# A change to a kernel

A Trainium2 kernel in Tile for eight cores. Each change is traced through the code before it is run; then its result is given, and at the end why.

## The inputs

From the reference program:

~~~python
kernel_name = 'mk_flamingo_gated_d1_seqx_r4_0ad9af'
~~~

The reference program's inputs, by name, type and shape, before any split over the cores:

~~~text
x: bfloat16 [64, 128, 256]
ctx_1024: bfloat16 [64, 128, 256]
g_xattn: bfloat16 [1]
g_ffn: bfloat16 [1]
L0_xattn_Wq: bfloat16 [256, 256]
L0_xattn_bq: bfloat16 [256]
L0_xattn_Wk: bfloat16 [256, 256]
L0_xattn_bk: bfloat16 [256]
L0_xattn_Wv: bfloat16 [256, 256]
L0_xattn_bv: bfloat16 [256]
L0_xattn_Wo: bfloat16 [256, 256]
L0_xattn_bo: bfloat16 [256]
L0_ffn_router_w1: bfloat16 [256, 128]
L0_ffn_router_w2: bfloat16 [128, 16]
L0_ffn_w1: bfloat16 [16, 256, 512]
L0_ffn_w2: bfloat16 [16, 256, 512]
L0_ffn_w3: bfloat16 [16, 512, 256]
~~~

## The kernel

This version passes the check below. Lines that stand in the diff are not repeated here, as marked.

~~~python
import numpy as np
import concourse.bass as bass
from concourse import mybir
from concourse.libnrt import PhysicalAddress, get_dma_mask_from_physical, logical_to_physical_core_id
BF = mybir.dt.bfloat16
FP16 = mybir.dt.float16
F32 = mybir.dt.float32
ACTF = mybir.ActivationFunctionType
OP = mybir.AluOpType
ET = mybir.EngineType
NB = 8
HB = 4
NE = 16
G = 2
GT = G * 128
CAP = 64
NEG = -3.0e38
def input_shard_spec():
    ax = ("core_a", "core_b", "hbm")
    return {"x": (ax, None, None), "ctx_1024": (ax, None, None)}
def _consts():
    t = np.arange(128, dtype=np.float64)
    inv = 1.0 / 10000.0 ** (np.arange(0, 16, 2) / 16.0)
    r = np.arange(128)
    rr = r % 32
    i = rr % 16
    ang = t[None, :] * inv[i % 8][:, None]
# ... lines 28 to 47 stand in the diff
        tc.sbuf_pool(name="const", bufs=1) as cp,
# ... lines 49 to 85 stand in the diff
        nc.sync.dma_start(out=rw2[:], in_=ins["L0_ffn_router_w2"][:, :])
        w1s, w2s, w3s = [], [], []
        for e in range(NE):
            a = wp.tile([128, 2, 512], BF, name=f"w1_{e}")
            b = wp.tile([128, 2, 512], BF, name=f"w2_{e}")
            c = wp.tile([128, 4, 256], BF, name=f"w3_{e}")
            nc.sync.dma_start(out=a[:], in_=ins["L0_ffn_w1"][e].rearrange("(c p) f -> p c f", p=128))
# ... lines 93 to 381 stand in the diff
                lg = arm.logical
                rank = lg % 8
                lg0 = (lg - rank) % 128
# ... lines 385 to 421 stand in the diff
~~~

## The check

Each version is built for the chip and then run in the instruction-level simulator with its race detector on. The run must end, and the outputs must be finite and agree with the reference within bounds. A version can fail by a data race, a semaphore race, a deadlock, NaN or inf, wrong values, a read of memory that it has not written, or a refusal by the build. The simulator fills memory that was never written with NaN and refuses most reads of bytes that still belong to an earlier tile. Tile gives a tile its slot at its first write; tiles of one tag take their slots in the order in which the code first writes them, while other ready work may be reordered; a deadlock over slots is found when the kernel is built.

## Change 1, to the kernel above

~~~diff
--- before.py
+++ after.py
@@ -28,20 +28,15 @@
     tab = np.where((rr < 16)[:, None], np.cos(ang), np.sin(ang))
     same = (r[:, None] // 32) == (r[None, :] // 32)
     m = same & ((r[:, None] % 16) == (r[None, :] % 16))
-    f = np.zeros((128, 2 * 128 + 1 + 128 * 1), np.float32)
-    f[:, 0:128] = tab * 0.25
-    f[:, 128:256] = tab
-    f[:, 256] = r
-    f[:, 257:385] = np.eye(128)
-    h = np.zeros((128, 128 + 128 + 64), np.float32)
-    h[:, 0:128] = m
-    h[:, 128:256] = np.arange(128)[None, :]
-    h[:, 256:320] = np.arange(1, 65)[None, :]
-    return f, h
+    e = np.eye(128, dtype=np.float32)
+    f = np.concatenate([tab, tab * 0.25, m], axis=1).astype(np.float32)
+    h = np.concatenate([np.broadcast_to(np.arange(128), (128, 128)), np.broadcast_to(np.arange(1, 65), (128, 64)), r[:, None]], axis=1).astype(np.float32)
+    return e, f, h
 def kernel(tc, ins, outs):
     nc = tc.nc
     out = outs[0]
-    fc, hc = _consts()
+    ec, fc, hc = _consts()
+    ec_d = nc.inline_tensor(ec, name="econst")
     fc_d = nc.inline_tensor(fc, name="fconst")
     hc_d = nc.inline_tensor(hc, name="hconst")
     with (
@@ -49,37 +44,49 @@
         tc.sbuf_pool(name="wts", bufs=1) as wp,
         tc.sbuf_pool(name="io", bufs=1) as iop,
         tc.sbuf_pool(name="work", bufs=2) as wk,
-        tc.psum_pool(name="psum", bufs=8) as pp,
+        tc.psum_pool(name="psum", bufs=2) as pp,
     ):
         apc = tc.sbuf_pool(name="attn", bufs=2)
         ap = apc.__enter__()
-        fpc = None
-        def ps(dt=F32):
+        BUFS = {"S": 4, "pj": 2, "ov": 2}
+        def ps(tag, dt=F32):
             n = 512 if dt == F32 else 1024
-            return pp.tile([128, n], dt, name="psb", tag="psb")
+            return pp.tile([128, n], dt, name="ps" + tag, tag=tag, bufs=BUFS[tag])
         x_sb = ap.tile([128, NB, 256], BF, name="x_sb", bufs=1)
         c_sb = ap.tile([128, NB, 256], BF, name="c_sb", bufs=1)
         xd, cd = ins["x"], ins["ctx_1024"]
-        wn = {}
-        fct = ap.tile([128, 385], F32, name="fct", bufs=1)
-        hct = ap.tile([128, 320], F32, name="hct", bufs=1)
-        nc.sync.dma_start(out=x_sb[:, 0:2], in_=xd[0:2].rearrange("b t d -> t b d"))
-        for nm in ("q", "k", "v", "o"):
-            w = ap.tile([128, 2, 256], BF, name=f"wn_{nm}", bufs=1)
-            wn[nm] = w
-            nc.scalar.dma_start(out=w[:], in_=ins[f"L0_xattn_W{nm}"][:, :].rearrange("(c p) d -> p c d", p=128))
-        nc.sync.dma_start(out=c_sb[:, 0:2], in_=cd[0:2].rearrange("b t d -> t b d"))
-        nc.sync.dma_start(out=fct[:], in_=fc_d[:, :])
-        nc.sync.dma_start(out=hct[:], in_=hc_d[:, :])
+        ect = ap.tile([128, 128], F32, name="ect", bufs=1)
+        fct = ap.tile([128, 384], F32, name="fct", bufs=1)
+        hct = ap.tile([128, 193], F32, name="hct", bufs=1)
+        wn = {nm: ap.tile([128, 2, 256], BF, name=f"wn_{nm}", bufs=1) for nm in "qkvo"}
         rows = ap.tile([1, 4, 256], BF, name="rows", bufs=1)
         gr = cp.tile([1, 2], BF, name="gr")
+        def ldx(q, dst, src, b):
+            q.dma_start(out=dst[:, b:b + G], in_=src[b:b + G].rearrange("b t d -> t b d"))
+        def ldw(q, nm):
+            q.dma_start(out=wn[nm][:], in_=ins[f"L0_xattn_W{nm}"][:, :].rearrange("(c p) d -> p c d", p=128))
+        nc.sync.dma_start(out=ect[:], in_=ec_d[:, :])
+        ldw(nc.scalar, "k")
+        ldx(nc.sync, x_sb, xd, 0)
+        ldw(nc.scalar, "q")
+        ldx(nc.sync, c_sb, cd, 0)
+        nc.scalar.dma_start(out=fct[:], in_=fc_d[:, :])
         for j, nm in enumerate(("bq", "bk", "bv", "bo")):
-            nc.scalar.dma_start(out=rows[:, j], in_=ins[f"L0_xattn_{nm}"][:].unsqueeze(0))
-        nc.scalar.dma_start(out=gr[:, 0:1], in_=ins["g_xattn"][:].unsqueeze(0))
-        nc.scalar.dma_start(out=gr[:, 1:2], in_=ins["g_ffn"][:].unsqueeze(0))
+            nc.gpsimd.dma_start(out=rows[:, j], in_=ins[f"L0_xattn_{nm}"][:].unsqueeze(0))
+        ones_r = cp.tile([1, 128], BF, name="ones_r")
+        nc.vector.memset(ones_r[:], 1.0)
+        nhalf = cp.tile([128, 2], F32, name="nhalf")
+        nc.vector.memset(nhalf[:], -0.5)
+        warm = cp.tile([1, 1], F32, name="warm")
+        nc.scalar.activation(warm[:], nhalf[0:1, 0:1], ACTF.Tanh)
+        ldw(nc.sync, "v")
+        ldw(nc.sync, "o")
+        nc.gpsimd.dma_start(out=gr[:, 0:1], in_=ins["g_xattn"][:].unsqueeze(0))
+        nc.gpsimd.dma_start(out=gr[:, 1:2], in_=ins["g_ffn"][:].unsqueeze(0))
         for b0 in (2, 4, 6):
-            nc.sync.dma_start(out=x_sb[:, b0:b0 + 2], in_=xd[b0:b0 + 2].rearrange("b t d -> t b d"))
-            nc.sync.dma_start(out=c_sb[:, b0:b0 + 2], in_=cd[b0:b0 + 2].rearrange("b t d -> t b d"))
+            ldx(nc.sync, x_sb, xd, b0)
+            ldx(nc.sync, c_sb, cd, b0)
+        nc.sync.dma_start(out=hct[:], in_=hc_d[:, :])
         rw1 = cp.tile([128, 2, 128], BF, name="rw1")
         nc.sync.dma_start(out=rw1[:], in_=ins["L0_ffn_router_w1"][:, :].rearrange("(c p) d -> p c d", p=128))
         rw2 = cp.tile([128, 16], BF, name="rw2")
@@ -93,289 +100,315 @@
             nc.sync.dma_start(out=b[:], in_=ins["L0_ffn_w2"][e].rearrange("(c p) f -> p c f", p=128))
             nc.sync.dma_start(out=c[:], in_=ins["L0_ffn_w3"][e].rearrange("(c p) d -> p c d", p=128))
             w1s.append(a); w2s.append(b); w3s.append(c)
-        tabq = fct[:, 0:128]
-        tabk = fct[:, 128:256]
-        pidx_t = cp.tile([128, 1], F32, name="pidx")
-        nc.vector.tensor_copy(pidx_t[:], fct[:, 256:257])
-        pidx = pidx_t[:]
-        identf = fct[:, 257:385]
+        tabk = fct[:, 0:128]
+        tabq = fct[:, 128:256]
+        pidx = hct[:, 192:193]
         ident = cp.tile([128, 128], BF, name="ident")
         identh = cp.tile([128, 128], FP16, name="identh")
         mt = cp.tile([128, 128], BF, name="mt")
         itok = cp.tile([128, 128], BF, name="itok")
         iotc = cp.tile([128, 64], BF, name="iotc")
-        nc.vector.tensor_copy(ident[:], identf)
-        nc.vector.tensor_copy(identh[:], identf)
-        nc.vector.tensor_copy(mt[:], hct[:, 0:128])
-        nc.vector.tensor_copy(itok[:], hct[:, 128:256])
-        nc.vector.tensor_copy(iotc[:], hct[:, 256:320])
-        ones_r = cp.tile([1, 128], BF, name="ones_r")
-        nc.gpsimd.memset(ones_r[:], 1.0)
-        nhalf = cp.tile([128, 1], F32, name="nhalf")
-        nc.gpsimd.memset(nhalf[:], -0.5)
-        ones64 = cp.tile([64, 128], F32, name="ones64")
-        nc.gpsimd.memset(ones64[:], 1.0)
-        v_all = ap.tile([128, 4, 16, 17], BF, name="v_all", bufs=1)
-        nc.gpsimd.memset(v_all[:, :, :, 16:17], 1.0)
-        rw2p = cp.tile([128, HB, 128], BF, name="rw2p")
-        nc.gpsimd.memset(rw2p[:], 0.0)
-        for b in range(HB):
-            nc.gpsimd.tensor_copy(rw2p[:, b, 16 * b:16 * b + 16], rw2[:])
+        nc.vector.tensor_copy(ident[:], ect[:])
+        nc.vector.tensor_copy(identh[:], ect[:])
+        nc.vector.tensor_copy(mt[:], fct[:, 256:384])
         def wtrans(nm):
-            t = ps(BF)
+            t = ps("S", BF)
             v = t[:, 0:512].rearrange("p (c e) -> p c e", c=2)
-            for ec in range(2):
+            for e2 in range(2):
                 for dc in range(2):
-                    nc.tensor.transpose(v[:, dc, ec * 128:(ec + 1) * 128], wn[nm][:, ec, dc * 128:(dc + 1) * 128], ident[:])
+                    nc.tensor.transpose(v[:, dc, e2 * 128:(e2 + 1) * 128], wn[nm][:, e2, dc * 128:(dc + 1) * 128], ident[:])
             return v
         waug = {}
-        for nm in ("q", "k"):
+        for nm in ("k", "q"):
             v = wtrans(nm).rearrange("p c (h i) -> p (c h) i", i=16)
             wa = cp.tile([128, 2, 512], BF, name=f"waug_{nm}")
             wv = wa[:].rearrange("p c (h i) -> p (c h) i", i=32)
             nc.vector.tensor_copy(wv[:, :, 0:16], v)
-            nc.vector.tensor_scalar(wv[:, :, 16:24], v[:, :, 8:16], -1.0, None, OP.mult)
+            nc.scalar.mul(wv[:, :, 16:24], v[:, :, 8:16], -1.0)
             nc.scalar.copy(wv[:, :, 24:32], v[:, :, 0:8])
             waug[nm] = wa
-        wvT = cp.tile([128, 2, 256], BF, name="wvT")
-        nc.vector.tensor_copy(wvT[:], wtrans("v"))
-        woT = cp.tile([128, 2, 256], BF, name="woT")
-        nc.vector.tensor_copy(woT[:], wtrans("o"))
         raug = ap.tile([1, 2, 512], BF, name="raug", bufs=1)
-        for j in range(2):
+        for j in (1, 0):
             rv = raug[:, j].rearrange("p (h i) -> p h i", i=32)
             sv = rows[:, j].rearrange("p (h i) -> p h i", i=16)
-            nc.vector.tensor_copy(rv[:, :, 0:16], sv)
-            nc.vector.tensor_scalar(rv[:, :, 16:24], sv[:, :, 8:16], -1.0, None, OP.mult)
-            nc.vector.tensor_copy(rv[:, :, 24:32], sv[:, :, 0:8])
-        bps = ps()
-        for j in range(2):
+            nc.gpsimd.tensor_copy(rv[:, :, 0:16], sv)
+            nc.gpsimd.tensor_scalar(rv[:, :, 16:24], sv[:, :, 8:16], -1.0, None, OP.mult)
+            nc.gpsimd.tensor_copy(rv[:, :, 24:32], sv[:, :, 0:8])
+        bps = ps("ov")
+        for j in (1, 0):
             for m in range(4):
                 nc.tensor.matmul(bps[:, 4 * j + m:4 * j + m + 1], lhsT=raug[:, j, m * 128:(m + 1) * 128], rhs=ones_r[:, 0:1], start=True, stop=True)
+        bcol = cp.tile([128, 12], F32, name="bcol")
+        nc.vector.tensor_copy(bcol[:, 0:8], bps[:, 0:8])
+        wvT = cp.tile([128, 2, 256], BF, name="wvT")
+        nc.scalar.copy(wvT[:], wtrans("v"))
+        woT = cp.tile([128, 2, 256], BF, name="woT")
+        nc.scalar.copy(woT[:], wtrans("o"))
+        bp2 = ps("ov")
         for c in range(2):
-            nc.tensor.matmul(bps[:, 8 + c:9 + c], lhsT=rows[:, 2, c * 128:(c + 1) * 128], rhs=ones_r[:, 0:1], start=True, stop=True)
-        nc.tensor.matmul(bps[:, 10:12], lhsT=ones_r[:], rhs=gr[:], start=True, stop=True)
-        bcol = cp.tile([128, 12], F32, name="bcol")
-        nc.vector.tensor_copy(bcol[:], bps[:, 0:12])
+            nc.tensor.matmul(bp2[:, 8 + c:9 + c], lhsT=rows[:, 2, c * 128:(c + 1) * 128], rhs=ones_r[:, 0:1], start=True, stop=True)
+        nc.tensor.matmul(bp2[:, 10:12], lhsT=ones_r[:], rhs=gr[:], start=True, stop=True)
+        nc.vector.tensor_copy(bcol[:, 8:12], bp2[:, 8:12])
         tg = cp.tile([128, 2], F32, name="tg")
         nc.scalar.activation(tg[:], bcol[:, 10:12], ACTF.Tanh)
         bvb = ap.tile([128, 2, 128], BF, name="bvb", bufs=1)
-        nc.vector.tensor_copy(bvb[:], bcol[:, 8:10].unsqueeze(2).broadcast_to([128, 2, 128]))
-        bop = ps()
-        for c in range(2):
-            nc.tensor.matmul(bop[:, 0:256], lhsT=bvb[:, c], rhs=woT[:, c], start=(c == 0), stop=False)
-        nc.tensor.matmul(bop[:, 0:256], lhsT=ones_r[:], rhs=rows[:, 3], start=False, stop=True)
+        nc.gpsimd.tensor_copy(bvb[:], bcol[:, 8:10].unsqueeze(2).broadcast_to([128, 2, 128]))
         tgbo = cp.tile([128, 256], F32, name="tgbo")
-        nc.vector.tensor_scalar(tgbo[:], bop[:, 0:256], tg[:, 0:1], None, OP.mult)
+        def late_consts():
+            bop = ps("ov")
+            for c in range(2):
+                nc.tensor.matmul(bop[:, 0:256], lhsT=bvb[:, c], rhs=woT[:, c], start=(c == 0), stop=False)
+            nc.tensor.matmul(bop[:, 0:256], lhsT=ones_r[:], rhs=rows[:, 3], start=False, stop=True)
+            nc.vector.tensor_scalar(tgbo[:], bop[:, 0:256], tg[:, 0:1], None, OP.mult)
+            nc.gpsimd.memset(v_all[:, :, :, 16:17], 1.0)
+        ones64 = cp.tile([64, 128], F32, name="ones64")
+        v_all = ap.tile([128, 4, 16, 17], BF, name="v_all", bufs=1)
+        rw2p = cp.tile([128, HB, 128], BF, name="rw2p")
+        def later_consts():
+            nc.gpsimd.tensor_copy(itok[:], hct[:, 0:128])
+            nc.gpsimd.tensor_copy(iotc[:], hct[:, 128:192])
+            nc.gpsimd.memset(ones64[:], 1.0)
+            nc.gpsimd.memset(rw2p[:], 0.0)
+            for b in range(HB):
+                nc.gpsimd.tensor_copy(rw2p[:, b, 16 * b:16 * b + 16], rw2[:])
         x1 = iop.tile([128, NB, 256], F32, name="x1")
         h16 = iop.tile([128, NB, 256], FP16, name="h16")
         zr = iop.tile([128, NB, 16], F32, name="zr")
-        def layernorm(dst, src, uid):
-            st = wk.tile([128, 6], F32, name="bst", tag="bst", bufs=4)
-            mv = wk.tile([128, 2], F32, name="bmv", tag="bmv", bufs=4)
-            rs = wk.tile([128, 1], F32, name="brs", tag="brs", bufs=4)
-            ve = wk.tile([128, 1], F32, name="bve", tag="bve", bufs=4)
-            nc.vector.bn_stats(st[:], src)
-            nc.vector.bn_aggr(mv[:], st[:])
-            nc.gpsimd.tensor_scalar(ve[:], mv[:, 1:2], 1e-5, None, OP.add)
-            nc.gpsimd.tensor_tensor(rs[:], ve[:], nhalf[:], OP.pow)
-            nc.vector.tensor_scalar(dst, src, mv[:, 0:1], rs[:], OP.subtract, OP.mult)
-        def attention(grp):
-            bs = list(range(grp * G, grp * G + G))
+        def lnstats(srcs):
+            n = len(srcs)
+            mv = wk.tile([128, 2, 2], F32, name="bmv", tag="bmv", bufs=4)
+            rs = wk.tile([128, 2], F32, name="brs", tag="brs", bufs=4)
+            ve = wk.tile([128, 2], F32, name="bve", tag="bve", bufs=4)
+            for j, src in enumerate(srcs):
+                st = wk.tile([128, 6], F32, name="bst", tag="bst", bufs=4)
+                nc.vector.bn_stats(st[:], src)
+                nc.vector.bn_aggr(mv[:, j], st[:])
+            nc.gpsimd.tensor_scalar(ve[:, 0:n], mv[:, 0:n, 1], 1e-5, None, OP.add)
+            nc.gpsimd.tensor_tensor(rs[:, 0:n], ve[:, 0:n], nhalf[:, 0:n], OP.pow)
+            return mv, rs
+        def proj(grp):
+            b0 = grp * G
             xnT = ap.tile([128, 2, G, 128], FP16, name="xnT", tag="xnT")
             cT = ap.tile([128, 2, G, 128], BF, name="cT", tag="cT")
-            for j, b in enumerate(bs):
+            tb = ps("pj", BF)
+            tbv = tb[:, 0:512].rearrange("p (c j t) -> p c j t", c=2, j=G)
+            for j in range(G):
+                for c in range(2):
+                    nc.tensor.transpose(tbv[:, c, j], c_sb[:, b0 + j, c * 128:(c + 1) * 128], ident[:])
+            nc.vector.tensor_copy(cT[:], tbv)
+            mv, rs = lnstats([x_sb[:, b0], x_sb[:, b0 + 1]])
+            t = ps("pj", FP16)
+            tv = t[:, 0:512].rearrange("p (c j t) -> p c j t", c=2, j=G)
+            for j in range(G):
                 xn = ap.tile([128, 256], FP16, name="xn", tag="xn")
-                layernorm(xn[:], x_sb[:, b], b)
-                t = ps(FP16)
-                tb = ps(BF)
+                eng = nc.vector if grp == 0 else nc.gpsimd
+                eng.tensor_scalar(xn[:], x_sb[:, b0 + j], mv[:, j, 0:1], rs[:, j:j + 1], OP.subtract, OP.mult)
                 for c in range(2):
-                    nc.tensor.transpose(t[:, c * 128:(c + 1) * 128], xn[:, c * 128:(c + 1) * 128], identh[:])
-                    nc.tensor.transpose(tb[:, c * 128:(c + 1) * 128], c_sb[:, b, c * 128:(c + 1) * 128], ident[:])
-                nc.scalar.copy(xnT[:, :, j], t[:, 0:256].rearrange("p (c t) -> p c t", c=2))
-                nc.scalar.copy(cT[:, :, j], tb[:, 0:256].rearrange("p (c t) -> p c t", c=2))
+                    nc.tensor.transpose(tv[:, c, j], xn[:, c * 128:(c + 1) * 128], identh[:])
+            nc.scalar.copy(xnT[:], tv)
             qab = ap.tile([128, 4, G, 128], BF, name="qab", tag="qab")
             kab = ap.tile([128, 4, G, 128], BF, name="kab", tag="kab", bufs=1)
             kr = ap.tile([128, 4, G, 128], BF, name="kr", tag="kr")
             for m in range(4):
                 for (nm, src, dst, tab, bc) in (("k", cT, kab, tabk, 4), ("q", xnT, qab, tabq, 0)):
-                    t = ps()
+                    t = ps("pj")
                     for c in range(2):
                         nc.tensor.matmul(t[:, 0:GT], lhsT=waug[nm][:, c, m * 128:(m + 1) * 128], rhs=src[:, c].rearrange("p b t -> p (b t)"), start=(c == 0), stop=(c == 1))
                     nc.vector.scalar_tensor_tensor(dst[:, m], t[:, 0:GT].rearrange("p (b t) -> p b t", b=G), bcol[:, bc + m:bc + m + 1], tab.unsqueeze(1).broadcast_to([128, G, 128]), OP.add, OP.mult)
-                t = ps()
-                nc.tensor.matmul(t[:, 0:GT], lhsT=mt[:], rhs=kab[:, m].rearrange("p b t -> p (b t)"), start=True, stop=True)
-                nc.scalar.copy(kr[:, m].rearrange("p b t -> p (b t)"), t[:, 0:GT])
-            for j, b in enumerate(bs):
-                t = ps()
+            for mm in range(2):
+                t = ps("pj")
+                nc.tensor.matmul(t[:], lhsT=mt[:], rhs=kab[:, 2 * mm:2 * mm + 2].rearrange("p m b t -> p (m b t)"), start=True, stop=True)
+                nc.scalar.copy(kr[:, 2 * mm:2 * mm + 2].rearrange("p m b t -> p (m b t)"), t[:])
+            t = ps("pj")
+            for j in range(G):
                 for c in range(2):
-                    nc.tensor.matmul(t[:, 0:256], lhsT=cT[:, c, j], rhs=wvT[:, c], start=(c == 0), stop=(c == 1))
-                nc.scalar.copy(v_all[:, b % 4, :, 0:16], t[:, 0:256].rearrange("p (h i) -> p h i", i=16))
-            for j, b in enumerate(bs):
-                pt = ap.tile([128, 4, 4, 128], BF, name="pt", tag="pt")
-                sb4 = [ps() for _ in range(4)]
+                    nc.tensor.matmul(t[:, j * 256:(j + 1) * 256], lhsT=cT[:, c, j], rhs=wvT[:, c], start=(c == 0), stop=(c == 1))
+            vb = (b0 % 4)
+            nc.scalar.copy(v_all[:, vb:vb + 2, :, 0:16], t[:].rearrange("p (b h i) -> p b h i", b=G, i=16))
+            return qab, kr
+        def scores(grp, j, qk):
+            qab, kr = qk
+            pt = ap.tile([128, 4, 4, 128], BF, name="pt", tag="pt")
+            sb4 = [ps("S") for _ in range(4)]
+            for m in range(4):
+                for g in range(4):
+                    nc.tensor.matmul(sb4[g][:, m * 128:(m + 1) * 128], lhsT=kr[32 * g:32 * g + 32, m, j], rhs=qab[32 * g:32 * g + 32, m, j], start=True, stop=True)
+            for g in range(4):
+                nc.scalar.activation(pt[:, g].rearrange("p m t -> p (m t)"), sb4[g][:], ACTF.Exp)
+            return pt
+        def scores_max(grp, j, qk):
+            qab, kr = qk
+            pt = ap.tile([128, 4, 4, 128], BF, name="pt", tag="pt")
+            for g in range(4):
+                s = ps("S")
                 for m in range(4):
-                    for g in range(4):
-                        nc.tensor.matmul(sb4[g][:, m * 128:(m + 1) * 128], lhsT=kr[32 * g:32 * g + 32, m, j], rhs=qab[32 * g:32 * g + 32, m, j], start=True, stop=True)
-                for g in range(4):
-                    nc.scalar.activation(pt[:, g].rearrange("p m t -> p (m t)"), sb4[g][:], ACTF.Exp)
-                av = ps()
-                for g in range(4):
-                    for m in range(4):
-                        hh = 4 * m + g
-                        nc.tensor.matmul(av[:, hh * 17:hh * 17 + 17], lhsT=pt[:, g, m], rhs=v_all[:, b % 4, hh], start=True, stop=True)
-                avv = av[:, 0:272].rearrange("p (h i) -> p h i", i=17)
-                nc.vector.reciprocal(zr[:, b].unsqueeze(2), avv[:, :, 16:17])
-                o = ap.tile([128, 256], BF, name="o", tag="o")
-                nc.vector.tensor_tensor(o[:].rearrange("p (h i) -> p h i", i=16), avv[:, :, 0:16], zr[:, b].unsqueeze(2).broadcast_to([128, 16, 16]), OP.mult)
-                tb = ps(BF)
-                for c in range(2):
-                    nc.tensor.transpose(tb[:, c * 128:(c + 1) * 128], o[:, c * 128:(c + 1) * 128], ident[:])
-                oT = ap.tile([128, 2, 128], BF, name="oT", tag="oT")
-                nc.scalar.copy(oT[:].rearrange("p c t -> p (c t)"), tb[:, 0:256])
-                xb = ap.tile([128, 256], F32, name="xb", tag="xb")
-                nc.gpsimd.tensor_tensor(xb[:], x_sb[:, b], tgbo[:], OP.add)
-                t = ps()
-                for c in range(2):
-                    nc.tensor.matmul(t[:, 0:256], lhsT=oT[:, c], rhs=woT[:, c], start=(c == 0), stop=(c == 1))
-                nc.vector.scalar_tensor_tensor(x1[:, b], t[:, 0:256], tg[:, 0:1], xb[:], OP.mult, OP.add)
-        def router(half):
-            bs = list(range(half * HB, half * HB + HB))
-            hT = ap.tile([128, 2, HB, 128], FP16, name="hT", tag="hT", bufs=1)
-            for j, b in enumerate(bs):
-                layernorm(h16[:, b], x1[:, b], b)
-                t = ps(FP16)
-                for c in range(2):
-                    nc.tensor.transpose(t[:, c * 128:(c + 1) * 128], h16[:, b, c * 128:(c + 1) * 128], identh[:])
-                nc.vector.tensor_copy(hT[:, :, j], t[:, 0:256].rearrange("p (c t) -> p c t", c=2))
-            t = ps()
+                    nc.tensor.matmul(s[:, m * 128:(m + 1) * 128], lhsT=qab[32 * g:32 * g + 32, m, j], rhs=kr[32 * g:32 * g + 32, m, j], start=True, stop=True)
+                mx = wk.tile([128, 4], F32, name="smx", tag="smx", bufs=1)
+                nc.vector.tensor_reduce(mx[:], s[:].rearrange("p (m k) -> p m k", m=4), mybir.AxisListType.X, OP.max)
+                nc.vector.tensor_scalar(mx[:], mx[:], -1.0, None, OP.mult)
+                p = ap.tile([128, 4, 128], BF, name="xb", tag="xb")
+                for m in range(4):
+                    nc.scalar.activation(p[:, m], s[:, m * 128:(m + 1) * 128], ACTF.Exp, bias=mx[:, m:m + 1])
+                t = ps("pj", BF)
+                for m in range(4):
+                    nc.tensor.transpose(t[:, m * 128:(m + 1) * 128], p[:, m], ident[:])
+                nc.scalar.copy(pt[:, g].rearrange("p m t -> p (m t)"), t[:, 0:512])
+            return pt
+        def av(b, pt):
+            a = ps("ov")
+            for g in range(4):
+                for m in range(4):
+                    hh = 4 * m + g
+                    nc.tensor.matmul(a[:, hh * 17:hh * 17 + 17], lhsT=pt[:, g, m], rhs=v_all[:, b % 4, hh], start=True, stop=True)
+            avv = a[:, 0:272].rearrange("p (h i) -> p h i", i=17)
+            nc.vector.reciprocal(zr[:, b].unsqueeze(2), avv[:, :, 16:17])
+            o = ap.tile([128, 256], BF, name="o", tag="o")
+            nc.vector.tensor_tensor(o[:].rearrange("p (h i) -> p h i", i=16), avv[:, :, 0:16], zr[:, b].unsqueeze(2).broadcast_to([128, 16, 16]), OP.mult)
+            return o
+        def oproj(b, o):
+            tb = ps("ov", BF)
+            for c in range(2):
+                nc.tensor.transpose(tb[:, c * 128:(c + 1) * 128], o[:, c * 128:(c + 1) * 128], ident[:])
+            oT = ap.tile([128, 2, 128], BF, name="oT", tag="oT")
+            nc.scalar.copy(oT[:].rearrange("p c t -> p (c t)"), tb[:, 0:256])
+            xb = ap.tile([128, 256], F32, name="xb", tag="xb")
+            nc.gpsimd.tensor_tensor(xb[:], x_sb[:, b], tgbo[:], OP.add)
+            t = ps("ov")
+            for c in range(2):
+                nc.tensor.matmul(t[:, 0:256], lhsT=oT[:, c], rhs=woT[:, c], start=(c == 0), stop=(c == 1))
+            nc.vector.scalar_tensor_tensor(x1[:, b], t[:, 0:256], tg[:, 0:1], xb[:], OP.mult, OP.add)
+        def hln(b, hT):
+            mv, rs = lnstats([x1[:, b]])
+            nc.vector.tensor_scalar(h16[:, b], x1[:, b], mv[:, 0, 0:1], rs[:, 0:1], OP.subtract, OP.mult)
+            t = ps("ov", FP16)
+            for c in range(2):
+                nc.tensor.transpose(t[:, c * 128:(c + 1) * 128], h16[:, b, c * 128:(c + 1) * 128], identh[:])
+            nc.vector.tensor_copy(hT[:, :, b % HB], t[:, 0:256].rearrange("p (c t) -> p c t", c=2))
+        def new_hT():
+            return ap.tile([128, 2, HB, 128], FP16, name="hT", tag="hT", bufs=1)
+        def router(hT):
+            t = ps("ov")
             for c in range(2):
                 nc.tensor.matmul(t[:], lhsT=rw1[:, c], rhs=hT[:, c].rearrange("p b t -> p (b t)"), start=(c == 0), stop=(c == 1))
-            th = ap.tile([128, 512], F32, name="th", tag="th", bufs=1)
-            nc.scalar.activation(th[:], t[:], ACTF.Tanh, scale=0.5)
-            r2 = th
-            nc.vector.scalar_tensor_tensor(r2[:], th[:], 1.0, t[:], OP.add, OP.mult)
+            r2 = ap.tile([128, 512], F32, name="r2", tag="r2", bufs=1)
+            nc.scalar.activation(r2[:], t[:], ACTF.Tanh, scale=0.5)
+            nc.vector.scalar_tensor_tensor(r2[:], r2[:], 1.0, t[:], OP.add, OP.mult)
             rh = ap.tile([128, HB, 128], BF, name="rh", tag="rh", bufs=1)
             rl = ap.tile([128, HB, 128], BF, name="rl", tag="rl", bufs=1)
             nc.vector.tensor_copy(rh[:].rearrange("p b t -> p (b t)"), r2[:])
-            nc.gpsimd.tensor_tensor(rl[:].rearrange("p b t -> p (b t)"), r2[:], rh[:].rearrange("p b t -> p (b t)"), OP.subtract)
-            lp = ps()
+            nc.vector.tensor_tensor(rl[:].rearrange("p b t -> p (b t)"), r2[:], rh[:].rearrange("p b t -> p (b t)"), OP.subtract)
+            lp = ps("ov")
             n = 0
-            for j in range(HB):
-                for rr in (rh, rl):
+            for rr in (rh, rl):
+                for j in range(HB):
                     nc.tensor.matmul(lp[:, 0:128], lhsT=rw2p[:, j], rhs=rr[:, j], start=(n == 0), stop=(n == 7))
                     n += 1
-            return lp
-        def topk(half, lp):
-            L = wk.tile([64, 128], F32, name="L", tag="L", bufs=1)
+            L = wk.tile([64, 128], F32, name="L", tag="L", bufs=2)
             nc.vector.tensor_copy(L[:], lp[0:64, 0:128])
+            return L
+        def topk(half, L, XT, iw):
             m8 = wk.tile([64, 8, 8], F32, name="m8", tag="m8", bufs=1)
+            sm = wk.tile([64, 8], F32, name="sm", tag="sm", bufs=1)
+            ex = wk.tile([64, 128], F32, name="ex", tag="ex", bufs=1)
             cur = L
             for r in range(8):
                 nc.vector.max(m8[:, r], cur[:])
+                if r == 0:
+                    nc.gpsimd.tensor_scalar(sm[:, 0:1], m8[:, 0, 0:1], -0.5, None, OP.mult)
+                    nc.scalar.activation(ex[:], L[:], ACTF.Exp, bias=sm[:, 0:1], scale=0.5, accum_out=sm[:, 1:2])
                 nx = wk.tile([64, 128], F32, name="tkw", tag="tkw")
                 nc.vector.match_replace(nx[:], m8[:, r], cur[:], NEG)
                 cur = nx
-            sm = wk.tile([64, 8], F32, name="sm", tag="sm", bufs=1)
-            nc.vector.tensor_scalar(sm[:, 0:1], m8[:, 0, 0:1], -0.5, None, OP.mult)
-            ex = wk.tile([64, 128], F32, name="ex", tag="ex", bufs=1)
-            nc.scalar.activation(ex[:], L[:], ACTF.Exp, bias=sm[:, 0:1], scale=0.5, accum_out=sm[:, 1:2])
             mask = wk.tile([64, 128], F32, name="mask", tag="mask", bufs=1)
             nc.vector.tensor_tensor(mask[:], cur[:], L[:], OP.not_equal)
+            cum = wk.tile([64, 128], F32, name="cum", tag="cum", bufs=1)
+            nc.vector.tensor_tensor_scan(cum[:], ones64[:], mask[:], 0.0, OP.mult, OP.add)
+            pw = wk.tile([64, 2, 128], BF, name="pw", tag="pw", bufs=1)
+            nc.vector.tensor_tensor(pw[:, 0], cum[:], mask[:], OP.mult)
+            tp = ps("pj", BF)
+            nc.tensor.transpose(tp[:, 0:64], pw[:, 0], ident[0:64, 0:64])
+            pT = wk.tile([128, NE, HB], BF, name="pT", tag="pT", bufs=1)
+            nc.vector.tensor_copy(pT[:], tp[:, 0:64].rearrange("p (b e) -> p e b", b=HB))
+            sel = wk.tile([128, NE, HB, CAP], BF, name="sel", tag="sel", bufs=1)
+            for ee in range(NE):
+                eng = nc.vector
+                eng.tensor_tensor(sel[:, ee], iotc[:].unsqueeze(1).broadcast_to([128, HB, CAP]), pT[:, ee].unsqueeze(2).broadcast_to([128, HB, CAP]), OP.is_equal)
             me = wk.tile([64, 128], F32, name="me", tag="me", bufs=1)
             nc.vector.scalar_tensor_tensor(me[:], ex[:], 1.0, mask[:], OP.mult, OP.mult, accum_out=sm[:, 2:3])
             nc.vector.scalar_tensor_tensor(sm[:, 3:4], sm[:, 1:2], 1e-9, sm[:, 2:3], OP.mult, OP.add)
             nc.vector.reciprocal(sm[:, 4:5], sm[:, 3:4])
-            pw = wk.tile([64, 2, 128], BF, name="pw", tag="pw", bufs=1)
             nc.vector.tensor_scalar(pw[:, 1], me[:], sm[:, 4:5], tg[0:64, 1:2], OP.mult, OP.mult)
-            cum = wk.tile([64, 128], F32, name="cum", tag="cum", bufs=1)
-            nc.vector.tensor_tensor_scan(cum[:], ones64[:], mask[:], 0.0, OP.mult, OP.add)
-            nc.vector.tensor_tensor(pw[:, 0], cum[:], mask[:], OP.mult)
-            tp = ps(BF)
-            for k in range(2):
-                nc.tensor.transpose(tp[:, 64 * k:64 * k + 64], pw[:, k], ident[0:64, 0:64])
-            pT = wk.tile([128, NE, HB], BF, name="pT", tag="pT", bufs=1)
-            nc.vector.tensor_copy(pT[:], tp[:, 0:64].rearrange("p (b e) -> p e b", b=HB))
-            RW = wk.tile([128, NE, 2, 4], BF, name="RW", tag="RW", bufs=1)
-            nc.vector.tensor_copy(RW[:, :, :, 0], pidx.unsqueeze(1).broadcast_to([128, NE, 2]))
-            nc.vector.tensor_copy(RW[:, :, :, 1:3], tp[:, 64:128].rearrange("p (bp b2 e) -> p e bp b2", b2=2, e=NE))
-            sel = wk.tile([128, NE, HB, CAP], BF, name="sel", tag="sel", bufs=1)
-            for e0 in range(0, NE, 2):
-                for ee in (e0, e0 + 1):
-                    nc.vector.tensor_tensor(sel[:, ee], iotc[:].unsqueeze(1).broadcast_to([128, HB, CAP]), pT[:, ee].unsqueeze(2).broadcast_to([128, HB, CAP]), OP.is_equal)
-            XT = [None] * NE
-            for e in range(NE):
-                XT[e] = wk.tile([128, 2, HB, CAP], FP16, name="XT", tag="XT", bufs=16)
             for eh in range(0, NE, 2):
                 for c in range(2):
-                    t = ps()
+                    t = ps("pj")
                     tv = t[:].rearrange("p (e b c) -> p e b c", e=2, b=HB)
                     for j in range(HB):
                         nc.tensor.matmul(tv[:, :, j], lhsT=h16[:, half * HB + j, c * 128:(c + 1) * 128], rhs=sel[:, eh:eh + 2, j], start=True, stop=True)
-                    for q in range(2):
-                        if q:
-                            nc.scalar.copy(XT[eh + q][:, c], tv[:, q])
-                        else:
-                            nc.vector.tensor_copy(XT[eh + q][:, c], tv[:, q])
-            ip = ps()
+                    if c:
+                        nc.scalar.copy(XT[:, eh:eh + 2, c], tv)
+                    else:
+                        nc.vector.tensor_copy(XT[:, eh:eh + 2, c], tv)
+            t2 = ps("pj", BF)
+            nc.tensor.transpose(t2[:, 0:64], pw[:, 1], ident[0:64, 0:64])
+            RW = wk.tile([128, NE, 2, 4], BF, name="RW", tag="RW", bufs=1)
+            nc.vector.tensor_copy(RW[:, :, :, 0], pidx.unsqueeze(1).broadcast_to([128, NE, 2]))
+            nc.vector.tensor_copy(RW[:, :, :, 1:3], t2[:, 0:64].rearrange("p (bp b2 e) -> p e bp b2", b2=2, e=NE))
+            ip = ps("pj")
             ipv = ip[:, 0:128].rearrange("p (j k) -> p j k", k=4)
             for e in range(NE):
                 for bp in range(2):
                     nc.tensor.matmul(ipv[:, 2 * e + bp, 0:3], lhsT=sel[:, e, 2 * bp:2 * bp + 2].rearrange("p b c -> p (b c)"), rhs=RW[:, e, bp, 0:3], start=True, stop=True)
-            iw = wk.tile([128, 2, 32], F32, name="iw", tag="iw", bufs=1)
             nc.vector.tensor_copy(iw[:, 0], ipv[:, :, 0])
             nc.vector.tensor_copy(iw[0:64, 1], ipv[0:64, :, 1])
             nc.vector.tensor_copy(iw[64:128, 1], ipv[64:128, :, 2])
+        def new_xt():
+            XT = wk.tile([128, NE, 2, HB, CAP], FP16, name="XT", tag="XT", bufs=1)
+            iw = wk.tile([128, 2, 32], F32, name="iw", tag="iw", bufs=1)
             return XT, iw
-        def selt(t):
-            XT, iw = t
-            selT = fp[0].tile([128, 32, 128], BF, name="selT", tag="selT", bufs=1)
-            for j in range(32):
-                nc.vector.tensor_scalar(selT[:, j], itok[:], iw[:, 0, j:j + 1], iw[:, 1, j:j + 1], OP.is_equal, OP.mult)
-            return XT, selT
-        def ffn(half, XT, selT, o_sb):
-            acc = [ps(), ps()]
+        def selt(q, iw):
+            selT = fpool.tile([128, NE, 128], BF, name="selT", tag="selT", bufs=2)
+            for e in range(NE):
+                j = 2 * e + q % 2
+                nc.vector.tensor_scalar(selT[:, e], itok[:], iw[:, 0, j:j + 1], iw[:, 1, j:j + 1], OP.is_equal, OP.mult)
+            return selT
+        def ffn(q, XT, selT):
+            bp = q % 2
+            acc = [ps("ov"), ps("ov")]
             eos = {}
             def combine(es):
                 for e in es:
-                    for bp in range(2):
-                        for b2 in range(2):
-                            nc.tensor.matmul(acc[b2][:, bp * 256:(bp + 1) * 256], lhsT=selT[64 * b2:64 * b2 + 64, 2 * e + bp], rhs=eos[e][64 * b2:64 * b2 + 64, bp], start=(e == 0 and bp == 0), stop=(e == NE - 1 and bp == 1), skip_group_check=True)
+                    for b2 in range(2):
+                        nc.tensor.matmul(acc[b2][:, 0:256], lhsT=selT[64 * b2:64 * b2 + 64, e], rhs=eos[e][64 * b2:64 * b2 + 64], start=(e == 0), stop=(e == NE - 1))
+            def down(e, a):
+                t = ps("pj")
+                for f in range(4):
+                    nc.tensor.matmul(t[:, 0:256], lhsT=a[:, f], rhs=w3s[e][:, f], start=(f == 0), stop=(f == 3))
+                eo = fpool.tile([128, 256], BF, name="eo", tag="eo", bufs=8)
+                nc.scalar.copy(eo[:], t[:, 0:256])
+                eos[e] = eo
             pend = []
             for e in range(NE):
-                a = fp[0].tile([128, 4, HB * CAP], BF, name="a", tag="a", bufs=3)
-                xt = XT[e][:].rearrange("p k b c -> p k (b c)")
-                for fh in range(2):
-                    g = ps(); v = ps()
-                    for f2 in range(2):
-                        f = 2 * fh + f2
+                g = ps("S"); v = ps("S")
+                for (d, w) in ((g, w1s[e]), (v, w2s[e])):
+                    for f in range(4):
                         for k in range(2):
-                            nc.tensor.matmul(g[:, f2 * 256:(f2 + 1) * 256], lhsT=w1s[e][:, k, f * 128:(f + 1) * 128], rhs=xt[:, k], start=(k == 0), stop=(k == 1))
-                    for f2 in range(2):
-                        f = 2 * fh + f2
-                        for k in range(2):
-                            nc.tensor.matmul(v[:, f2 * 256:(f2 + 1) * 256], lhsT=w2s[e][:, k, f * 128:(f + 1) * 128], rhs=xt[:, k], start=(k == 0), stop=(k == 1))
-                    sg = fp[0].tile([128, 512], F32, name="sg", tag="sg", bufs=3)
-                    nc.scalar.activation(sg[:], g[:], ACTF.Silu)
-                    nc.vector.tensor_tensor(a[:, 2 * fh:2 * fh + 2].rearrange("p f n -> p (f n)"), sg[:], v[:], OP.mult)
+                            nc.tensor.matmul(d[:, f * 128:(f + 1) * 128], lhsT=w[:, k, f * 128:(f + 1) * 128], rhs=XT[:, e, k, 2 * bp:2 * bp + 2].rearrange("p b c -> p (b c)"), start=(k == 0), stop=(k == 1))
+                sg = fpool.tile([128, 512], F32, name="sg", tag="sg", bufs=3)
+                nc.scalar.activation(sg[:], g[:], ACTF.Silu)
+                a = fpool.tile([128, 4, 128], BF, name="a", tag="a", bufs=4)
+                nc.vector.tensor_tensor(a[:].rearrange("p f n -> p (f n)"), sg[:], v[:], OP.mult)
                 pend.append((e, a))
-                if len(pend) > 1 or e == NE - 1:
-                    todo = pend if e == NE - 1 else pend[:1]
-                    pend = [] if e == NE - 1 else pend[1:]
-                    for (ee, aa) in todo:
-                        t = ps()
-                        for bp in range(2):
-                            for f in range(4):
-                                nc.tensor.matmul(t[:, bp * 256:(bp + 1) * 256], lhsT=aa[:, f, bp * 128:(bp + 1) * 128], rhs=w3s[ee][:, f], start=(f == 0), stop=(f == 3))
-                        eo = fp[0].tile([128, 2, 256], BF, name="eo", tag="eo", bufs=6)
-                        nc.scalar.copy(eo[:].rearrange("p b d -> p (b d)"), t[:])
-                        eos[ee] = eo
-                if e in (5, 9, 13):
-                    combine(range(e - 5, e - 1))
+                if len(pend) > 2:
+                    down(*pend.pop(0))
+                if e in (7, 11):
+                    combine(range(e - 7, e - 3))
+            combine(range(8, 12))
+            while pend:
+                down(*pend.pop(0))
             combine(range(12, 16))
+            o = o_sb[:, q]
             for b2 in range(2):
-                nc.vector.tensor_tensor(o_sb[:].rearrange("p (bp b2) d -> p b2 bp d", b2=2)[:, b2], acc[b2][:].rearrange("p (b d) -> p b d", b=2), x1[:].rearrange("p (h bp b2) d -> p h b2 bp d", h=2, b2=2)[:, half, b2], OP.add)
-        fp = [None]
+                nc.vector.tensor_tensor(o[:, b2], acc[b2][:, 0:256], x1[:, 2 * q + b2], OP.add)
         def arms():
             for arm in tc.SwitchCoreId([ET.Pool], n=256):
                 node = int(arm) // 128
@@ -385,37 +418,55 @@
                 phys = [logical_to_physical_core_id(lg0 + r, node, trn_type="TRN2") for r in range(8)]
                 masks = [get_dma_mask_from_physical(phys[r], phys[0]) for r in range(8)]
                 yield rank, PhysicalAddress.from_phys(phys[0], node_id=node), masks
-        def send(half, o_sb, cc):
-            land = land_t[:, half]
-            nc.sync.dma_start(out=out[half * HB:half * HB + HB].rearrange("b t d -> t b d"), in_=o_sb[:])
+        def send(q, cc):
+            o = o_sb[:, q]
+            nc.sync.dma_start(out=out[2 * q:2 * q + 2].rearrange("b t d -> t b d"), in_=o)
             for rank, pa, masks in arms():
                 if rank == 0:
-                    cc.wait_entry_barrier(synchronizes=[land])
-                    if half == 1:
+                    cc.wait_entry_barrier(synchronizes=[land[q]])
+                    if q == 3:
                         tot = sum(bin(masks[r]).count("1") for r in range(1, 8))
-                        for h in range(2):
-                            cc.wait_inc(cc.sems[h], tot, acquire=[land_t[:, h]])
+                        for h in range(4):
+                            cc.wait_inc(cc.sems[h], tot, acquire=[land[h]])
                             for r in range(1, 8):
-                                lb = 8 * r + h * HB
-                                nc.gpsimd.dma_start(out[lb:lb + HB].rearrange("b t d -> t b d"), land_t[:, h, r - 1].rearrange("p (b d) -> p b d", b=HB))
+                                lb = 8 * r + h * 2
+                                nc.gpsimd.dma_start(out[lb:lb + 2], land[h, r - 1])
                 else:
-                    cc.remote_dma(land[:, rank - 1], o_sb[:].rearrange("p b d -> p (b d)"), remote_sem=cc.sems[half], pid=pa.pnc, routing_id=pa.rid, dma_engine_mask=masks[rank])
-        attention(0)
-        attention(1)
-        lp0 = router(0)
-        attention(2)
-        attention(3)
-        lp1 = router(1)
-        t0 = topk(0, lp0)
+                    cc.remote_dma(land[q, rank - 1].rearrange("b t d -> t b d"), o, remote_sem=cc.sems[q], pid=pa.pnc, routing_id=pa.rid, dma_engine_mask=masks[rank])
+        def attn_group(grp, qk, sc, hT):
+            for j in range(G):
+                b = grp * G + j
+                o = av(b, sc(grp, j, qk))
+                oproj(b, o)
+                hln(b, hT)
+        hT = new_hT()
+        qk = proj(0)
+        late_consts()
+        attn_group(0, qk, scores, hT)
+        later_consts()
+        attn_group(1, proj(1), scores, hT)
+        qk = proj(2)
+        L0 = router(hT)
+        hT = new_hT()
+        XT, iw = new_xt()
+        attn_group(2, qk, scores, hT)
+        qk = proj(3)
+        topk(0, L0, XT, iw)
+        attn_group(3, qk, scores, hT)
+        L1 = router(hT)
         apc.__exit__(None, None, None)
         with tc.sbuf_pool(name="ffn", bufs=1, reuse_waits="tile") as fpool:
-            fp[0] = fpool
-            land_t = fpool.tile([128, 2, 7, HB * 256], BF, name="land")
-            o0 = fpool.tile([128, HB, 256], BF, name="o0")
-            o1 = fpool.tile([128, HB, 256], BF, name="o1")
-            ffn(0, *selt(t0), o0)
-            with tc.collective(replica_groups=[list(range(8))], shared_outs=[land_t[:]], sems=2) as cc:
-                send(0, o0, cc)
-                t1 = topk(1, lp1)
-                ffn(1, *selt(t1), o1)
-                send(1, o1, cc)
+            land = nc.dram_tensor("land", [4, 7, 2, 128, 256], BF)
+            o_sb = fpool.tile([128, 4, 2, 256], BF, name="o_sb")
+            ffn(0, XT, selt(0, iw))
+            sT = selt(1, iw)
+            with tc.collective(replica_groups=[list(range(8))], shared_outs=[land[:, :, :, :, :]], sems=4) as cc:
+                send(0, cc)
+                XT1, iw1 = fpool.tile([128, NE, 2, HB, CAP], FP16, name="XT1", tag="XT1", bufs=1), fpool.tile([128, 2, 32], F32, name="iw1", bufs=1)
+                topk(1, L1, XT1, iw1)
+                ffn(1, XT, sT)
+                send(1, cc)
+                ffn(2, XT1, selt(2, iw1))
+                send(2, cc)
+                ffn(3, XT1, selt(3, iw1))
+                send(3, cc)
~~~

### Trace

1. Hunks in order.
   - `_consts` returns three arrays: `e` [128,128], `f` [128,384] = tab, tab*0.25, m, and `h` [128,193] = 0..127, 1..64, r.
   - PSUM: one tag of 8 slots becomes tags S 4, pj 2, ov 2.
   - Loads are reordered over three queues, and `ect`, `fct`, `hct` sit in pool attn.
   - `pidx` becomes `hct[:, 192:193]`; the tile `pidx_t` in const is gone.
   - Constant setup is split into `late_consts` and `later_consts`.
   - Attention is split into `proj`, `scores`, `av`, `oproj`, `hln`. `scores_max` is defined and never passed as `sc`.
   - `topk` writes a single `XT` and `iw` that the caller gives it.
   - `selt` and `ffn` work on quarters q = 0..3.
   - `land` becomes a DRAM tensor, with four semaphores and four sends.

2. Do the constant columns match? `tabk = fct[:, 0:128]` is tab, `tabq` is tab*0.25, and `mt` comes from 256:384, which is m. `itok` takes hct 0:128 and `iotc` takes 128:192. Column 192 is r. All agree.

3. Does PSUM fit, and do the rings turn? 4+2+2 = 8 banks of 2 KiB.
   - `scores` takes all four S slots, one per row group g, so row tiles 0, 32, 64 and 96 never share a bank. The Trainium skill's PSUM page requires software to keep row tiles apart in a bank.
   - `proj` takes tb and then t on pj, and each is evacuated by a copy.
   - `ffn` holds both ov slots as `acc`. `down` uses pj and g, v use S, so nothing else needs ov until the two final adds.

4. Do the accumulation groups survive? In `ffn`, `d[:, f*128:(f+1)*128]` closes k = 0,1 before the next f starts. A later start clears only bits over a finished group. `acc[b2]` has start only at e = 0, and the two b2 row tiles (0 and 64) go to different banks. The `bop` group starts at c = 0 and ends with the bias row. These hold.

5. The eo ring with 8 slots: at e = 2 the first `down(0)` runs, and at e = 7 `down(5)`, then combine(0..3). At e = 10 eo[8] needs slot 0, already combined. At e = 11 combine(4..7) runs; at e = 14 eo[12] reuses slot 4. After the loop eos 0..13 exist, combine(8..11) runs, the two pending downs follow, then combine(12..15). The `a` ring holds at most three pending plus the new one, which is four slots. No cycle here.

6. Quarter indices: q = 2*half+bp, `j = 2*e + q % 2` picks bp, and `XT[:, e, k, 2*bp:2*bp+2]` gives 128 columns ordered (b2, cap). `selT` rows 64*b2.. match `iw[0:64,1]` and `iw[64:128,1]`. `x1[:, 2*q + b2]` is the right batch. For q = 2,3 the call passes XT1 and iw1.

7. SBUF in bytes per partition, padded to 32.
   - wts: 16*3*2048 = 98304.
   - io: 12800.
   - const: 10848.
   - work: XT 16384, sel 8192, the others 6048, so 30624.
   - attn: x_sb and c_sb 8192; ect, fct, hct 2848; wn 4096; rows and raug 4096; bvb 512; v_all 2176; xnT, cT, xn 5120; qab, kab, kr 10240; pt 8192; o, oT, xb 4096; hT, r2, rh, rl 6144; together 55712.
   - Sum: 208288 against about 212,800. It fits. The ffn pool (4096+8192+6144+4096+4096+16384+256 = 43264) is smaller than attn, whose space it takes.

8. Are the first reads all covered? `v_all` columns 0:16 are written by `proj`, and column 16 by the memset in `late_consts`, before the first `av`. `ones64`, `itok`, `iotc` and `rw2p` are written in `later_consts`, before `router` and `topk`. `tgbo` precedes `oproj`. `nhalf` has two columns, enough for `nhalf[:, 0:n]`. `bcol` 0:8 and 8:12 are written separately, both before their readers.

9. Engine legality: the new gpsimd operations (`raug`, `bvb`, `xn`, `sm`) have only SBUF operands. `bvb` reads `bcol`, which is SBUF. Readers of PSUM are vector and scalar. Transposes have 2-byte outputs at unit step and even counts.

10. The sends: `land[q, rank-1].rearrange("b t d -> t b d")` is [128,2,256], as is `o`. Rank 0 waits on `cc.sems[h]` for h = 0..3, each with its own total and `acquire=[land[h]]`, before copying `land[h, r-1]` to `out[lb:lb+2]`. Each quarter has its own semaphore, so no increment of another quarter can meet the wait.

11. Which tiles of attn are read after `apc.__exit__(None, None, None)`? Behind it come `ffn`, `selt`, `send` and `topk(1, L1, XT1, iw1)`. `selt` reads `itok` (const) and `iw` (work or ffn). `topk` reads L (work), `ones64`, `iotc`, `ident`, `tg` (const), `h16` (io), and `pidx`. The last is no const tile any more: `pidx = hct[:, 192:193]`, with `hct = ap.tile([128, 193], F32, name="hct", bufs=1)`. The line `nc.vector.tensor_copy(RW[:, :, :, 0], pidx.unsqueeze(1).broadcast_to([128, NE, 2]))` in the second `topk` therefore reads a tile whose pool has closed. The earlier code copied this column into const with `nc.vector.tensor_copy(pidx_t[:], fct[:, 256:257])`; that copy is removed.

12. Can that read still find r? The ffn pool opens over the space attn gave back, and before `topk(1)` in code order it writes selT twice, sg, a, eo and `o_sb`. `hct` is 772 bytes in the early part of attn if tiles lie in call order (x_sb 4096, c_sb 4096, ect 512, fct 1536: from 10240). With o_sb at 0 and selT at 4096..12288, the second selT slot covers it. Printed lines do not fix the layout. If the release of `hct` counted the late read, ffn tiles over it would wait, and the copy into RW depends only on RW's slot, so it might be brought forward and the kernel could pass. If the release stands at the pool's exit, the read meets another tile's bytes or is refused.

13. Weighing: the PSUM rings, indices, space and sends close. The one open fault is the late read of `hct` through `pidx` in the second `topk`. The forecast is a read of bytes that no longer belong to that tile. A refusal at build, or a wait cycle over the reused space, is the less likely form, and a pass remains possible if releases follow every accessor.

Verdict before the run: it reads memory that it has not written, or goes out of bounds (chance of passing: 33 in 100).

### Result

The version passed the check.

## Why change 1 passed

A near version was refused by the build:

~~~text
AssertionError: tensor_tensor on nc.gpsimd: is_equal with in0 dt.bfloat16, in1 dt.bfloat16 and out dt.bfloat16 has no Pool-engine datapath: with a floating-point out the Pool engine runs only pow, or add, subtract and mult on floating-point inputs (neuron-cc: NCC_IBIR766 "the Pool engine only supports pow/add/subtract/mult for float TensorTensor", or NCC_IXCG966 / NCC_IXCG083 when in0 is a 32- or 64-bit integer); use nc.vector.tensor_tensor
~~~

From that version to this one (the hunks that bear on the fault; 2 others are left out):

~~~diff
--- before.py
+++ after.py
@@ -332,5 +332,5 @@
             sel = wk.tile([128, NE, HB, CAP], BF, name="sel", tag="sel", bufs=1)
             for ee in range(NE):
-                eng = nc.gpsimd if ee % 3 == 2 else nc.vector
+                eng = nc.vector
                 eng.tensor_tensor(sel[:, ee], iotc[:].unsqueeze(1).broadcast_to([128, HB, CAP]), pT[:, ee].unsqueeze(2).broadcast_to([128, HB, CAP]), OP.is_equal)
             me = wk.tile([64, 128], F32, name="me", tag="me", bufs=1)
~~~

The risk that the near version demonstrates is the engine of the comparison in `topk`. Its selector `eng = nc.gpsimd if ee % 3 == 2 else nc.vector` sent `ee` = 2, 5, 8, 11 and 14 to Pool, and the build refused `is_equal` with bfloat16 operands there. The rule is the message's: with a floating-point output, Pool `tensor_tensor` runs only pow, or add, subtract and mult on floating-point inputs. The passing line `eng = nc.vector` puts all sixteen comparisons on Vector. The Pool `tensor_tensor` calls that remain keep to the listed ops: `OP.pow` in `lnstats` on F32 tiles, and `OP.add` for `xb`.

The other risky place is `pidx = hct[:, 192:193]`, read by the second `topk` after `apc.__exit__(None, None, None)`. Tile's release of a tile depends on all its accessors, and the new pool is opened with `reuse_waits="tile"`. Likely, then, any ffn tile laid over `hct` waits for that copy into `RW`. The copy needs only `RW`'s single slot, which frees once the first `topk`'s `ip` matmuls finish, so no cycle is visible. Whether the bytes overlap at all is not printed, so the pass does not show which of the two protected the read.

On a chip. No chip run of this version is shown, and a pass in the simulator leaves that open.

The trace in hindsight. Steps 11 and 12 led to the forecast. They found a real late read, `pidx.unsqueeze(1)`, but step 13 treated a release at pool exit as the likelier case. Nothing printed supported that. Releases that depend on every accessor, together with `reuse_waits="tile"`, pointed the other way, and step 12 had already seen that the copy can run early.

Step 9 closed too soon. It checked only that Pool operands lie in SBUF, not whether Pool has the op for the dtype. The comparison's `eng = nc.vector` and `OP.is_equal` were never examined, although the near version broke there.

Step 10 says rank 0 waits on `cc.sems[h]`. By default `wait_inc` only declares the count. The later reads of `land[h]`, the buffers in `acquire=`, are what wait. The totals are not separate either: one `tot` is declared on all four semaphores.

The byte sums of step 7 and the `eo` ring of step 5 recount correctly. The `a` count of step 5 is one too high: `pend` holds at most two tiles when a new one is taken, so three are held, and the fourth slot is spare. The list in step 9 also leaves out the copies into `itok` and `iotc`, which moved to Pool as well; their operands are in SBUF.

To carry over. When elementwise work is spread over engines, check each Pool `tensor_tensor` for op and dtype as well as memory. When a tile is read after its pool's exit, ask what its release depends on before forecasting a stale read.
